# A change to a kernel

A Trainium2 kernel in raw Bass. Each change is traced through the code before it is run; then its result is given, and at the end why.

## The inputs

From the reference program:

~~~python
kernel_name = 'mk_xattn_ffn_d1_seqx_r2_2a8f8b'
~~~

The reference program's inputs, by name, type and shape:

~~~text
x: float32 [32, 256, 512]
ctx_1024: float32 [32, 256, 512]
mask_SxS2_bk0: bool [256, 256]
L0_xattn_wq: float32 [512, 512]
L0_xattn_bq: float32 [512]
L0_xattn_wk: float32 [512, 512]
L0_xattn_bk: float32 [512]
L0_xattn_wv: float32 [512, 512]
L0_xattn_bv: float32 [512]
L0_xattn_wo: float32 [512, 512]
L0_xattn_bo: float32 [512]
L0_ffn_w_gate: float32 [512, 8]
L0_ffn_c_fc: float32 [8, 512, 1536]
L0_ffn_c_proj: float32 [8, 768, 512]
~~~

## The kernel

This version passes the check below. Parts that the changes do not touch are left out, as marked.

~~~python
import concourse.bass as bass
from concourse import mybir
F32 = mybir.dt.float32
F32R = mybir.dt.float32r
I32 = mybir.dt.int32
U32 = mybir.dt.uint32
U8 = mybir.dt.uint8
ALU = mybir.AluOpType
ACT = mybir.ActivationFunctionType
X_AXIS = mybir.AxisListType.X
P = 128
BATCH, SEQ, D = 32, 256, 512
HEADS, DK = 16, 32
TILES = SEQ // P
DC = D // P
HPC = P // DK
TOKENS = BATCH * SEQ
EXPERTS, TOP_K, CAPACITY = 8, 2, 2048
# ... lines 19 to 22 left out
CHUNK = 512
CT = CHUNK // P
CHUNKS = CAPACITY // CHUNK
LN_EPS = 1e-5
MASKED = 1e9
OVER = float(1 << 20)
# ... lines 29 to 34 stand in the diff
    eng.wait_ge(sem, value)
def is_step(n, number):
    return isinstance(n, int) and n == number
def settle(eng):
    eng.nop(nofuse=True)
def attention_block(nc, x, ctx_t, mask, w_attn, b_qk, b_v, b_o, w_gate, out, xn2_rows, table):
    from contextlib import ExitStack
    x_rows = x.rearrange("(b t p) d -> b p t d", t=TILES, p=P)
    out_rows = out[0:TOKENS, :].rearrange("(b t p) d -> b p t d", t=TILES, p=P)
    xn2_out = xn2_rows[0:TOKENS, :].rearrange("(b t p) d -> b p t d", t=TILES, p=P)
    with ExitStack() as stack:
        def sb(name, shape, dt=F32):
            return stack.enter_context(nc.sbuf_tensor(name, shape, dt))
        def ps(name, shape):
            return stack.enter_context(nc.psum_tensor(name, shape, F32))
        def sem(name):
# ... lines 51 to 57 stand in the diff
        bias_v = sb("bias_v", [P, D])
        bias_o = sb("bias_o", [P, D])
        mask_u8 = sb("mask_u8", [P, TILES, SEQ], U8)
# ... lines 61 to 63 left out
        before = sb("before", [P, P])
        ones = sb("ones", [P, P])
        expert_ids = sb("expert_ids", [P, EXPERTS])
# ... lines 67 to 93 stand in the diff
        rstd = sb("rstd", [P, 2, TILES])
        logits = sb("logits", [P, TILES, EXPERTS])
# ... lines 96 to 111 left out
        scores_ps = [ps(f"scores_ps{i}", [P, TILES, SEQ]) for i in range(2)]
        probs_t_ps = [ps(f"probs_t_ps{i}", [P, TILES, SEQ]) for i in range(2)]
        attn_ps = [ps(f"attn_ps{i}", [P, 512]) for i in range(2)]
# ... lines 115 to 128 stand in the diff
        ln1_rstd = sem("ln1_rstd")
        xn_ready = sem("xn_ready")
        xt_full = sem("xt_full")
        xt_hi_done = sem("xt_hi_done")
        xt_split = sem("xt_split")
        ct_hi_done = sem("ct_hi_done")
        ct_split = sem("ct_split")
        xbo_ready = sem("xbo_ready")
# ... lines 137 to 144 stand in the diff
        exped = sem("exped")
        inverted = sem("inverted")
        normed = sem("normed")
        turned = sem("turned")
        turned_copied = sem("turned_copied")
        attended = sem("attended")
        at_hi_done = sem("at_hi_done")
        at_split = sem("at_split")
        wo_full = sem("wo_full")
        x2_ready = sem("x2_ready")
        x2_stored = sem("x2_stored")
# ... lines 156 to 160 left out
        xn2_stored = sem("xn2_stored")
        x2t_full = sem("x2t_full")
        x2t_ready = sem("x2t_ready")
        logits_full = sem("logits_full")
# ... lines 165 to 170 left out
        place_used = sem("place_used")
# ... lines 172 to 174 left out
        def steps(eng, step):
            for n in range(-2, LOOPED):
                step(n, n % 2)
            with eng.Fori(LOOPED // 2, (BATCH - 3) // 2) as j:
                step(j * 2 + 1, 1, inner=True)
# ... lines 180 to 186 stand in the diff
            @block.sync
            def _(sp):
                sp.dma_start(wg[:, :, :], w_gate).then_inc(setup_loaded, 16)
                sp.dma_start(bias_qk[:, :, :], b_qk).then_inc(setup_loaded, 16)
# ... lines 191 to 220 stand in the diff
                sp.wait_ge(xn2_stored, 16 * BATCH)
            @block.gpsimd
# ... lines 223 to 229 stand in the diff
                               channel_multiplier=0).then_inc(pool_const, 1)
                nc.gpsimd.memset(half_pow[:, :], -0.5).then_inc(pool_const, 1)
                pool.wait_ge(pool_const, 6)
                nc.gpsimd.affine_select(out=ident[:, :], in_=ident[:, :], compare_op=ALU.not_equal, fill=1.0,
                                        base=0, pattern=[[-1, P]], channel_multiplier=1).then_inc(pool_const, 1)
                nc.gpsimd.affine_select(out=before[:, :], in_=before[:, :], compare_op=ALU.is_ge, fill=1.0,
                                        base=0, pattern=[[-1, P]], channel_multiplier=1).then_inc(pool_const, 1)
# ... lines 237 to 250 left out
                def step(n, p, inner=False):
                    q = 1 - p
                    for s in range(HEADS):
                        g = n * HEADS + s
                        if (s == 0 and has(n, inner, -1)) or (s > 0 and has(n, inner, 0)):
# ... lines 256 to 258 left out
                            for t in range(TILES):
                                last = nc.gpsimd.tensor_scalar(probs[:, r, t, :], probs[:, r, t, :],
                                                               row_inv[:, r, t:t + 1], 1.0, ALU.mult, ALU.mult)
                            last.then_inc(normed, 1)
                        if 1 <= s <= DC and has(n, inner, 2):
# ... lines 264 to 275 stand in the diff
                            root(1, n, ln2_var, ln2_shift, ln2_rstd)
                        if s == 7 and has(n, inner, 0):
# ... lines 278 to 289 stand in the diff
                                pool.wait_ge(defaults_stored, 16 * (EXPERTS + 2))
                            pool.wait_ge(rec_ready, n)
                            settle(pool)
# ... lines 293 to 302 left out
                pool.wait_ge(rec_stored, 16 * TILES * TOP_K * BATCH)
            @block.scalar
            def _(act):
                def step(n, p, inner=False):
                    q = 1 - p
                    heads = has(n, inner, 0)
# ... lines 309 to 317 stand in the diff
                            need(act, wo_full, n * TILES)
                        nc.scalar.copy(at[0][:, slot, :], attn_ps[slot % 2][:, 0:SEQ]).then_inc(at_hi_done, 1)
                    for s in range(HEADS):
                        g = n * HEADS + s
                        if tail if s < LAG else heads:
# ... lines 323 to 329 stand in the diff
                            for t in range(TILES):
                                last = nc.scalar.activation(probs[:, s % 4, t, :], neg_scores[:, s % 2, t, :],
# ... lines 332 to 372 stand in the diff
            @block.vector
            def _(dve):
                nc.vector.memset(ones[:, :], 1.0).then_inc(dve_const, 1)
                nc.vector.memset(members_before[:, :], 0.0).then_inc(dve_const, 1)
                dve.wait_ge(setup_loaded, 80)
                nc.vector.tensor_copy(mask_add[:, :, :], mask_u8[:, :, :]).then_inc(dve_const, 1)
                nc.vector.tensor_scalar(bias_qk[:, 0, :], bias_qk[:, 0, :], -SCALE, None, ALU.mult).then_inc(dve_const, 1)
                dve.wait_ge(dve_const, 4)
# ... lines 381 to 396 left out
                def normalise(which, source, dst, done):
# ... lines 398 to 400 left out
                    last.then_inc(done, 1)
                def step(n, p, inner=False):
                    q = 1 - p
# ... lines 404 to 414 stand in the diff
                                                at[0][:, slot, :].bitcast(F32), ALU.subtract).then_inc(at_split, 1)
                    for s in range(HEADS):
                        g = n * HEADS + s
                        if heads:
                            dve.wait_ge(scored, g + 1)
# ... lines 420 to 427 left out
                        if (s == 0 and tail) or (s > 0 and heads):
                            r = (s - 1) % 4
# ... lines 430 to 443 stand in the diff
                            attn_lo(n * DC + (s - LAG) // HPC - 1, (s - LAG) // HPC - 1)
                        if s in (4, 5) and tail:
                            t = s - 4
# ... lines 447 to 454 stand in the diff
                            settle(dve)
                            need(dve, xn2_ready, n - 1)
                            moments_of(1, ln2_step, (n - 1) * TILES, x2, ln2_var)
                        if s == 7 and tail:
                            dve.wait_ge(ln2_rstd, n)
# ... lines 460 to 471 stand in the diff
                        if s in (11, 13) and proj:
                            t = (s - 11) // 2
# ... lines 474 to 488 stand in the diff
                            for t in range(TILES):
                                nc.vector.max(top[:, t, :], logits[:, t, :]).then_inc(route_step, 1)
                            dve.wait_ge(route_step, base + 2)
                            settle(dve)
                            for t in range(TILES):
                                nc.vector.max_index(top_at[:, t, :], top[:, t, :],
                                                    logits[:, t, :]).then_inc(route_step, 1)
# ... lines 496 to 501 left out
                            for k in range(TOP_K):
                                nc.vector.tensor_tensor(
                                    chosen[:, :, k, :],
                                    expert_ids[:, None, :].to_broadcast([P, TILES, EXPERTS]),
                                    top_id[:, :, k:k + 1].to_broadcast([P, TILES, EXPERTS]),
                                    ALU.is_equal).then_inc(route_step, 1)
# ... lines 508 to 514 stand in the diff
                                                    ALU.add).then_inc(route_step, 1)
# ... lines 516 to 518 left out
                            nc.vector.tensor_tensor(rec[:, :, :, 1].bitcast(F32), weight_exp[:, :, 0:TOP_K],
                                                    weight_inv[:, :, None].to_broadcast([P, TILES, TOP_K]),
                                                    ALU.mult).then_inc(route_step, 1)
                            nc.vector.tensor_copy(rec[:, :, :, 0], tok_ids[:, :, None].to_broadcast(
                                [P, TILES, TOP_K])).then_inc(route_step, 1)
# ... lines 524 to 533 stand in the diff
                                                    ALU.add).then_inc(place_used, 1)
                            for t in range(TILES):
                                if t:
                                    dve.wait_ge(route_step, base + 2)
                                nc.vector.tensor_tensor(members_before[:, :], members_before[:, :], member[:, t, :],
                                                        ALU.add).then_inc(route_step, 1)
                            dve.wait_ge(place_used, n)
                            nc.vector.tensor_tensor(place[:, :, :], place[:, :, :], over[:, :, :],
                                                    ALU.add).then_inc(route_step, 1)
# ... lines 543 to 548 left out
                            nc.vector.tensor_reduce(place_f[:, :, :], place_k[:, :, :, :], X_AXIS,
# ... lines 550 to 555 stand in the diff
                pe.wait_ge(pool_const, 11)
                pe.wait_ge(dve_const, 6)
                pe.wait_ge(setup_loaded, 80)
                def transposed(bank, source, t, done):
                    for c in range(DC):
                        last = nc.tensor.transpose(bank[:, c * P:(c + 1) * P], source[:, t, c * P:(c + 1) * P],
                                                   ident[:, :])
                    last.then_inc(done, 1)
                def columns(bank, i, m, matrix, rhs):
                    first = True
                    for c in range(DC):
                        for a, b in PASSES:
                            last = nc.tensor.matmul(bank[:, i * SEQ:(i + 1) * SEQ],
                                                    w_parts[a][:, matrix, c, m * P:(m + 1) * P], rhs[b][:, c, :],
# ... lines 570 to 584 stand in the diff
                    proj = has(n, inner, 1)
                    tail = has(n, inner, -1)
                    xt_rhs = [part[:, :, :] for part in xt]
                    ct_rhs = [part[:, q, :, :] for part in ct]
# ... lines 589 to 603 stand in the diff
                            need(pe, turned_copied, g - LAG - 1)
                            h = (s - LAG) % HEADS
# ... lines 606 to 611 left out
                        if tail if s <= LAG else heads:
# ... lines 613 to 618 left out
                            if h == 0:
                                pe.wait_ge(v_ready, of * TILES + TILES)
                            for u in range(TILES):
                                last = nc.tensor.matmul(attn_ps[c % 2][r:r + DK, 0:SEQ],
                                                        v[:, par, u, h * DK:(h + 1) * DK],
                                                        probs_t[:, h % 2, u, :],
                                                        start=(u == 0), stop=(u == TILES - 1))
                            last.then_inc(attended, 1)
# ... lines 627 to 703 stand in the diff
    from contextlib import ExitStack
    with ExitStack() as stack:
        def sb(name, shape, dt=F32):
            return stack.enter_context(nc.sbuf_tensor(name, shape, dt))
        def ps(name, shape):
            return stack.enter_context(nc.psum_tensor(name, shape, F32))
        def sem(name):
            return stack.enter_context(nc.semaphore(name))
# ... lines 712 to 720 left out
        xt = [sb("xe_hi", [P, 2, DC, CHUNK], F32R), sb("xe_lo", [P, 2, DC, CHUNK], F32R)]
# ... lines 722 to 741 left out
        xt_hi_done = sem("xe_hi_done")
        xt_split = sem("xe_split")
# ... lines 744 to 756 left out
        with nc.Block() as block:
# ... lines 758 to 819 left out
            def _(act):
# ... lines 821 to 839 left out
                def expert(e, final):
                    for i in range(CHUNKS):
# ... lines 842 to 854 left out
                        for t in range(CT):
# ... lines 856 to 861 left out
                            nc.scalar.activation(y[:, t, :], y_ps[t % 2][:, :], ACT.Copy,
                                                 scale=recs[:, i * CT + t, 1:2].bitcast(F32)).then_inc(y_ready, 1)
# ... lines 864 to 900 left out
            def _(pe):
# ... lines 902 to 912 left out
                def expert(e, final):
                    for i in range(CHUNKS):
                        q = e * CHUNKS + i
                        need(pe, xt_split, q * DC + DC)
                        for m in range(MC):
# ... lines 918 to 924 left out
                            for bank, half in ((a_ps[m % 2], 0), (g_ps[m % 2], GATE)):
                                first = True
                                for c in range(DC):
                                    for a, b in PASSES:
# ... lines 929 to 932 left out
                                        first = False
# ... lines 934 to 950 left out
    xn2_rows = nc.dram_tensor("xn2_rows", [TOKENS + P, D], F32, kind="Internal").ap()
# ... lines 952 to 983 left out
~~~

## The check

Each version is built for the chip and then run in the instruction-level simulator with its race detector on. The run must end, and the outputs must be finite and agree with the reference within bounds. A version can fail by a data race, a semaphore race, a deadlock, NaN or inf, wrong values, a read of memory that it has not written, or a refusal by the build. The simulator fills memory that was never written with NaN and refuses most reads of bytes that still belong to an earlier tile.

## Change 1, to the kernel above

~~~diff
--- before.py
+++ after.py
@@ -29,6 +29,9 @@
 SCALE = float(DK) ** -0.5
 LAG = 3
 PASSES = ((0, 0), (0, 1), (1, 0))
+HALVES = 2
+STACKED = 16 * len(PASSES) * HPC
+W_ORDER = (1, 0, 2, 3)
 def need(eng, sem, value):
     if isinstance(value, int) and value <= 0:
         return
@@ -51,7 +54,6 @@
             return stack.enter_context(nc.semaphore(name))
         w_hi = sb("w_hi", [P, 4, DC, D], F32R)
         w_lo = sb("w_lo", [P, 4, DC, D], F32R)
-        w_raw = sb("w_raw", [P, DC, D])
         w_parts = (w_hi, w_lo)
         wg = sb("wg", [P, DC, EXPERTS])
         bias_qk = sb("bias_qk", [P, 2, DC])
@@ -67,27 +69,30 @@
         list_base = sb("list_base", [P, TILES, EXPERTS])
         half_pow = sb("half_pow", [P, TILES])
         tok_ids = sb("tok_ids", [P, TILES])
-        zeros = sb("zeros", [P, D])
         default_rec = sb("default_rec", [P, SLOTS, 2], I32)
         xin = sb("xin", [P, 2, TILES, D])
         xn = sb("xn", [P, TILES, D])
         xt = [sb("xt_hi", [P, DC, SEQ], F32R), sb("xt_lo", [P, DC, SEQ], F32R)]
         x_bo = sb("x_bo", [P, TILES, D])
-        cin = sb("cin", [P, 2, DC, SEQ])
+        zeros = x_bo[:, 0, :]
+        cin = sb("cin", [P, DC, SEQ])
         ct = [sb("ct_hi", [P, 2, DC, SEQ], F32R), sb("ct_lo", [P, 2, DC, SEQ], F32R)]
-        qt = sb("qt", [P, 2, DC, SEQ])
-        kt = sb("kt", [P, 2, DC, SEQ])
+        qk = [sb("qk_hi", [P, 2, DC, SEQ], F32R), sb("qk_lo", [P, 2, DC, SEQ], F32R)]
+        stacks = [sb(f"{name}_stack", [len(PASSES) * DK, DC, HPC, SEQ], F32R) for name in "qk"]
         v = sb("v", [P, 2, TILES, D])
-        neg_scores = sb("neg_scores", [P, 2, TILES, SEQ])
+        scores_sb = sb("scores_sb", [P, 4, TILES, SEQ])
+        neg_scores = scores_sb[:, 0:2]
+        probs_t = scores_sb[:, 2:4]
         probs = sb("probs", [P, 4, TILES, SEQ])
-        probs_t = sb("probs_t", [P, 2, TILES, SEQ])
         low = sb("low", [P, 4, TILES])
         row_sum = sb("row_sum", [P, 4, TILES])
         row_inv = sb("row_inv", [P, 4, TILES])
         at = [sb("at_hi", [P, DC, SEQ], F32R), sb("at_lo", [P, DC, SEQ], F32R)]
-        x2 = sb("x2", [P, TILES, D])
-        xn2 = sb("xn2", [P, TILES, D])
-        x2t = sb("x2t", [P, DC, SEQ])
+        x2_xn2 = sb("x2_xn2", [P, 2, TILES, D])
+        x2, xn2 = x2_xn2[:, 0], x2_xn2[:, 1]
+        x2t = x2.rearrange("p t (c i) -> p (t c) i", i=SEQ)
+        w_raw = [a.rearrange("p a t (c i) -> p (a t c) i", i=i).rearrange("p (c j) i -> p c (j i)", j=D // i)
+                 for a, i in ((x2_xn2, D), (probs, SEQ), (v, D), (scores_sb, SEQ))]
         stats = sb("stats", [P, 2, TILES, 6])
         moments = sb("moments", [P, 2, TILES, 2])
         shifted = sb("shifted", [P, 2, TILES])
@@ -115,14 +120,14 @@
         bank_a = ps("bank_a", [P, 512])
         bank_b = ps("bank_b", [P, 512])
         setup_loaded = sem("setup_loaded")
-        w_loaded = sem("w_loaded")
+        w_loaded = [sem(f"w_loaded{i}") for i in range(4)]
         w_hi_done = sem("w_hi_done")
         w_split = sem("w_split")
         pool_const = sem("pool_const")
         dve_const = sem("dve_const")
         defaults_stored = sem("defaults_stored")
         x_loaded = [sem(f"x_loaded{i}") for i in range(2)]
-        c_loaded = [sem(f"c_loaded{i}") for i in range(2)]
+        c_loaded = sem("c_loaded")
         ln1_step = sem("ln1_step")
         ln1_var = sem("ln1_var")
         ln1_shift = sem("ln1_shift")
@@ -137,8 +142,10 @@
         q_full = sem("q_full")
         k_full = sem("k_full")
         v_full = sem("v_full")
+        qk_hi_done = [sem(f"{name}_hi_done") for name in "qk"]
         q_ready = sem("q_ready")
         k_ready = sem("k_ready")
+        stacked = [[sem(f"{name}_stacked{half}") for half in range(HALVES)] for name in "qk"]
         v_ready = sem("v_ready")
         scored = sem("scored")
         masked = sem("masked")
@@ -180,7 +187,11 @@
                 step(j * 2 + 2, 0, inner=True)
             for n in range(BATCH - 3, BATCH + 1):
                 step(n, n % 2)
+        X, Y = 0, 1
+        QK_AT = {1: (1, 0, Y), 2: (1, 1, X), 7: (0, 0, X), 9: (0, 1, Y)}
         LOOPED = 3
+        def bank_of(role, p):
+            return (bank_a, bank_b)[(role + p) % 2]
         def has(n, inner, ahead):
             return inner or 0 <= n + ahead < BATCH
         with nc.Block() as block:
@@ -191,30 +202,56 @@
                 sp.dma_start(bias_v[:, :], b_v).then_inc(setup_loaded, 16)
                 sp.dma_start(bias_o[:, :], b_o).then_inc(setup_loaded, 16)
                 sp.dma_start(mask_u8[:, :, :], mask.rearrange("(t p) k -> p t k", p=P)).then_inc(setup_loaded, 16)
-                def load(n, p):
-                    need(sp, ct_split, DC * (n - 1))
-                    sp.dma_start(cin[:, p, :, :], ctx_t[n]).then_inc(c_loaded[p], 16)
+                def load_w(i):
+                    sp.dma_start(w_raw[i], w_attn[W_ORDER[i]]).then_inc(w_loaded[i], 16)
+                def load_c(n):
+                    need(sp, ct_split, n * DC)
+                    settle(sp)
+                    sp.dma_start(cin[:, :, :], ctx_t[n]).then_inc(c_loaded, 16)
+                def load_x(n, p):
                     need(sp, xn_ready, n - 1)
                     need(sp, xbo_ready, n - 1)
+                    settle(sp)
                     sp.dma_start(xin[:, p, :, :], x_rows[n]).then_inc(x_loaded[p], 16)
+                def stack_heads(n, half):
+                    chunks = slice(half * DC // HALVES, (half + 1) * DC // HALVES)
+                    need(sp, scored, (n - 1) * HEADS + (half + 1) * HEADS // HALVES)
+                    settle(sp)
+                    for which, ready in ((1, k_ready), (0, q_ready)):
+                        sp.wait_ge(ready, n * DC + (half + 1) * DC // HALVES)
+                        for r in range(HPC):
+                            for i, parts in enumerate(PASSES):
+                                sp.dma_start(stacks[which][i * DK:(i + 1) * DK, chunks, r, :].bitcast(F32),
+                                             qk[parts[which]][r * DK:(r + 1) * DK, which, chunks, :].bitcast(F32)).then_inc(
+                                                 stacked[which][half], 16)
                 def step(n, p, inner=False):
-                    if has(n, inner, 2):
-                        load(n + 2, p)
                     if is_step(n, -2):
-                        for m in range(4):
-                            need(sp, w_split, m)
-                            sp.dma_start(w_raw[:, :, :], w_attn[m]).then_inc(w_loaded, 16)
+                        load_w(0)
+                        load_c(0)
+                        load_x(0, 0)
+                        for i in range(1, 4):
+                            load_w(i)
+                        load_c(1)
                         sp.wait_ge(pool_const, 8)
                         for e in range(EXPERTS):
                             sp.dma_start(table[e * CAPACITY:(e + 1) * CAPACITY, :].rearrange(
                                 "(p s) r -> p s r", p=P), default_rec[:, :, :]).then_inc(defaults_stored, 16)
-                        sp.dma_start(out[TOKENS:TOKENS + P, :], zeros[:, :]).then_inc(defaults_stored, 16)
-                        sp.dma_start(xn2_rows[TOKENS:TOKENS + P, :], zeros[:, :]).then_inc(defaults_stored, 16)
+                        sp.dma_start(out[TOKENS:TOKENS + P, :], zeros).then_inc(defaults_stored, 16)
+                        sp.dma_start(xn2_rows[TOKENS:TOKENS + P, :], zeros).then_inc(defaults_stored, 16)
+                        return
+                    if has(n, inner, 0):
+                        stack_heads(n, 1)
+                    if has(n, inner, 3):
+                        load_c(n + 3)
                     if has(n, inner, -1):
                         sp.wait_ge(x2_ready, n * TILES)
-                        sp.dma_start(out_rows[n - 1], x2[:, :, :]).then_inc(x2_stored, 16)
+                        sp.dma_start(out_rows[n - 1], x2).then_inc(x2_stored, 16)
                         sp.wait_ge(xn2_ready, n)
-                        sp.dma_start(xn2_out[n - 1], xn2[:, :, :]).then_inc(xn2_stored, 16)
+                        sp.dma_start(xn2_out[n - 1], xn2).then_inc(xn2_stored, 16)
+                    if has(n, inner, 2):
+                        load_x(n + 2, p)
+                    if has(n, inner, 1):
+                        stack_heads(n + 1, 0)
                 steps(sp, step)
                 sp.wait_ge(defaults_stored, 16 * (EXPERTS + 2))
                 sp.wait_ge(x2_stored, 16 * BATCH)
@@ -223,7 +260,7 @@
             def _(pool):
                 nc.gpsimd.memset(ident[:, :], 0.0).then_inc(pool_const, 1)
                 nc.gpsimd.memset(before[:, :], 0.0).then_inc(pool_const, 1)
-                nc.gpsimd.memset(zeros[:, :], 0.0).then_inc(pool_const, 1)
+                nc.gpsimd.memset(zeros, 0.0).then_inc(pool_const, 1)
                 nc.gpsimd.iota(default_rec[:, :, 0], pattern=[[0, SLOTS]], base=TOKENS,
                                channel_multiplier=1).then_inc(pool_const, 1)
                 nc.gpsimd.iota(default_rec[:, :, 1], pattern=[[0, SLOTS]], base=0,
@@ -264,12 +301,12 @@
                             c = s - 1
                             b = n + 2
                             if c == 0:
-                                pool.wait_ge(c_loaded[p], (n - p) * 8 + 32)
+                                pool.wait_ge(c_loaded, n * 16 + 48)
                                 need(pool, v_full, TILES * (n + 1))
                                 settle(pool)
-                            nc.gpsimd.tensor_copy(ct[0][:, p, c, :], cin[:, p, c, :]).then_inc(ct_hi_done, 1)
+                            nc.gpsimd.tensor_copy(ct[0][:, p, c, :], cin[:, c, :]).then_inc(ct_hi_done, 1)
                             pool.wait_ge(ct_hi_done, b * DC + c + 1)
-                            nc.gpsimd.tensor_tensor(ct[1][:, p, c, :], cin[:, p, c, :],
+                            nc.gpsimd.tensor_tensor(ct[1][:, p, c, :], cin[:, c, :],
                                                     ct[0][:, p, c, :].bitcast(F32),
                                                     ALU.subtract).then_inc(ct_split, 1)
                         if s == 6 and has(n, inner, -1):
@@ -278,12 +315,13 @@
                             pool.wait_ge(x_loaded[p], (n - p) * 8 + 16)
                             if is_step(n, 0):
                                 pool.wait_ge(setup_loaded, 80)
+                                pool.wait_ge(defaults_stored, 16 * (EXPERTS + 2))
                             need(pool, x2_ready, n * TILES)
                             settle(pool)
                             for t in range(TILES):
                                 last = nc.gpsimd.tensor_tensor(x_bo[:, t, :], xin[:, p, t, :], bias_o[:, :], ALU.add)
                             last.then_inc(xbo_ready, 1)
-                        if s == 10 and has(n, inner, 2):
+                        if s == 11 and has(n, inner, 2):
                             root(0, n + 3, ln1_var, ln1_shift, ln1_rstd)
                         if s == 15 and has(n, inner, -1):
                             if is_step(n, 1):
@@ -309,9 +347,10 @@
                     proj = has(n, inner, 1)
                     tail = has(n, inner, -1)
                     if is_step(n, -2):
-                        for m in range(4):
-                            act.wait_ge(w_loaded, 16 * (m + 1))
-                            nc.scalar.copy(w_hi[:, m, :, :], w_raw[:, :, :]).then_inc(w_hi_done, 1)
+                        for i, m in enumerate(W_ORDER):
+                            act.wait_ge(w_loaded[i], 16)
+                            nc.scalar.activation(w_hi[:, m, :, :], w_raw[i], ACT.Copy,
+                                                 scale=1.0 if m else -SCALE).then_inc(w_hi_done, 1)
                     def attn_hi(group, slot):
                         act.wait_ge(attended, group * HPC + HPC)
                         if slot == 0:
@@ -323,7 +362,7 @@
                             act.wait_ge(turned, g - LAG + 1)
                             need(act, attended, g - LAG - 1)
                             r = (s - LAG) % 2
-                            nc.scalar.copy(probs_t[:, r, :, :], probs_t_ps[r][:, :, :]).then_inc(turned_copied, 1)
+                            nc.scalar.copy(probs_t[:, r], probs_t_ps[r][:, :, :]).then_inc(turned_copied, 1)
                         if heads:
                             act.wait_ge(masked, g + 1)
                             need(act, turned, g - 3)
@@ -332,41 +371,36 @@
                                                             ACT.Exp, scale=-1.0, bias=low[:, s % 4, t:t + 1],
                                                             accum_out=row_sum[:, s % 4, t:t + 1])
                             last.then_inc(exped, 1)
-                        if s == 0 and proj:
-                            need(act, q_full, (n + 1) * 2)
-                            for t in range(TILES):
-                                act.wait_ge(xt_full, (n + 1) * TILES + t + 1)
-                                bank = (bank_a, bank_b)[t]
-                                nc.scalar.copy(xt[0][:, :, t * P:(t + 1) * P],
-                                               bank[:, :].rearrange("p (c i) -> p c i", c=DC)).then_inc(xt_hi_done, 1)
-                        for which, full, ready, dst, scale, at_slots in (
-                                (1, k_full, k_ready, kt, 1.0, (1, 3)), (0, q_full, q_ready, qt, -SCALE, (7, 9))):
-                            if s in at_slots and proj:
-                                half = at_slots.index(s)
-                                act.wait_ge(full, (n + 1) * 2 + half + 1)
-                                if half == 0:
-                                    need(act, scored, n * HEADS)
-                                if is_step(n, -1):
-                                    act.wait_ge(dve_const, 4)
-                                    act.wait_ge(setup_loaded, 80)
-                                bank = (bank_a, bank_b)[half]
-                                for i in range(2):
-                                    m = half * 2 + i
-                                    nc.scalar.activation(dst[:, q, m, :], bank[:, i * SEQ:(i + 1) * SEQ],
-                                                         ACT.Identity, scale=scale,
-                                                         bias=bias_qk[:, which, m:m + 1]).then_inc(ready, 1)
+                        if s in (0, 3) and proj:
+                            t = s // 3
+                            if t == 0:
+                                need(act, q_full, (n + 1) * 2)
+                            act.wait_ge(xt_full, (n + 1) * TILES + t + 1)
+                            nc.scalar.copy(xt[0][:, :, t * P:(t + 1) * P], bank_of((X, Y)[t], p)[:, :].rearrange(
+                                "p (c i) -> p c i", c=DC)).then_inc(xt_hi_done, 1)
+                        if s in QK_AT and proj:
+                            which, half, role = QK_AT[s]
+                            act.wait_ge((q_full, k_full)[which], (n + 1) * 2 + half + 1)
+                            need(act, stacked[which][half], (n + 1) * STACKED)
+                            if is_step(n, -1):
+                                act.wait_ge(dve_const, 4)
+                                act.wait_ge(setup_loaded, 80)
+                            for i in range(2):
+                                m = half * 2 + i
+                                nc.scalar.activation(qk[0][:, which, m, :],
+                                                     bank_of(role, p)[:, i * SEQ:(i + 1) * SEQ], ACT.Identity,
+                                                     bias=bias_qk[:, which, m:m + 1]).then_inc(qk_hi_done[which], 1)
                         if s == LAG and tail:
                             attn_hi(n * DC - 1, DC - 1)
                         if s > LAG and (s - LAG) % HPC == 0 and heads:
                             attn_hi(n * DC + (s - LAG) // HPC - 1, (s - LAG) // HPC - 1)
-                        if s == 10 and tail:
-                            need(act, logits_full, n - 1)
-                            for t in range(TILES):
-                                act.wait_ge(x2t_full, n * TILES - TILES + t + 1)
-                                bank = (bank_a, bank_b)[t]
-                                nc.scalar.copy(x2t[:, :, t * P:(t + 1) * P],
-                                               bank[:, :].rearrange("p (c i) -> p c i", c=DC)).then_inc(x2t_ready, 1)
-                        if s == 13 and tail:
+                        if s in (9, 11) and tail:
+                            t = (s - 9) // 2
+                            act.wait_ge(x2_stored, n * 16)
+                            act.wait_ge(x2t_full, n * TILES - TILES + t + 1)
+                            nc.scalar.copy(x2t[:, :, t * P:(t + 1) * P], bank_of(X, p)[:, :].rearrange(
+                                "p (c i) -> p c i", c=DC)).then_inc(x2t_ready, 1)
+                        if s == 14 and tail:
                             act.wait_ge(fall_ready, n)
                             nc.scalar.activation(weight_exp[:, :, :], fall[:, :, :], ACT.Exp).then_inc(weight_exped, 1)
                 steps(act, step)
@@ -404,11 +438,14 @@
                     heads = has(n, inner, 0)
                     proj = has(n, inner, 1)
                     tail = has(n, inner, -1)
+                    def split_w(i):
+                        m = W_ORDER[i]
+                        dve.wait_ge(w_hi_done, i + 1)
+                        nc.vector.scalar_tensor_tensor(w_lo[:, m, :, :], w_raw[i], 1.0 if m else -SCALE,
+                                                       w_hi[:, m, :, :].bitcast(F32), ALU.mult,
+                                                       ALU.subtract).then_inc(w_split, 1)
                     if is_step(n, -2):
-                        for m in range(4):
-                            dve.wait_ge(w_hi_done, m + 1)
-                            nc.vector.tensor_tensor(w_lo[:, m, :, :], w_raw[:, :, :], w_hi[:, m, :, :].bitcast(F32),
-                                                    ALU.subtract).then_inc(w_split, 1)
+                        split_w(0)
                     def attn_lo(group, slot):
                         dve.wait_ge(at_hi_done, group + 1)
                         nc.vector.tensor_tensor(at[1][:, slot, :], attn_ps[slot % 2][:, 0:SEQ],
@@ -430,14 +467,22 @@
                             dve.wait_ge(exped, g)
                             need(dve, normed, g - 4)
                             nc.vector.reciprocal(row_inv[:, r, :], row_sum[:, r, :]).then_inc(inverted, 1)
-                        if s == 0 and proj:
-                            for t in range(TILES):
-                                dve.wait_ge(xt_hi_done, (n + 1) * TILES + t + 1)
-                                bank = (bank_a, bank_b)[t]
-                                nc.vector.tensor_tensor(xt[1][:, :, t * P:(t + 1) * P],
-                                                        bank[:, :].rearrange("p (c i) -> p c i", c=DC),
-                                                        xt[0][:, :, t * P:(t + 1) * P].bitcast(F32),
-                                                        ALU.subtract).then_inc(xt_split, 1)
+                        if s in (0, 3) and proj:
+                            t = s // 3
+                            dve.wait_ge(xt_hi_done, (n + 1) * TILES + t + 1)
+                            nc.vector.tensor_tensor(xt[1][:, :, t * P:(t + 1) * P],
+                                                    bank_of((X, Y)[t], p)[:, :].rearrange("p (c i) -> p c i", c=DC),
+                                                    xt[0][:, :, t * P:(t + 1) * P].bitcast(F32),
+                                                    ALU.subtract).then_inc(xt_split, 1)
+                        if s in QK_AT and proj:
+                            which, half, role = QK_AT[s]
+                            for i in range(2):
+                                m = half * 2 + i
+                                dve.wait_ge(qk_hi_done[which], (n + 1) * DC + m + 1)
+                                nc.vector.scalar_tensor_tensor(
+                                    qk[1][:, which, m, :], bank_of(role, p)[:, i * SEQ:(i + 1) * SEQ],
+                                    bias_qk[:, which, m:m + 1], qk[0][:, which, m, :].bitcast(F32), ALU.add,
+                                    ALU.subtract).then_inc((q_ready, k_ready)[which], 1)
                         if s == LAG and tail:
                             attn_lo(n * DC - 1, DC - 1)
                         if s > LAG and (s - LAG) % HPC == 0 and heads:
@@ -447,8 +492,8 @@
                             dve.wait_ge(wo_full, n * TILES - TILES + t + 1)
                             if t == 0:
                                 dve.wait_ge(xbo_ready, n)
-                                need(dve, x2_stored, (n - 1) * 16)
-                            nc.vector.tensor_tensor(x2[:, t, :], (bank_a, bank_b)[t][:, :], x_bo[:, t, :],
+                                need(dve, logits_full, n - 1)
+                            nc.vector.tensor_tensor(x2[:, t, :], bank_of((X, Y)[t], p)[:, :], x_bo[:, t, :],
                                                     ALU.add).then_inc(x2_ready, 1)
                         if s == 5 and tail:
                             dve.wait_ge(x2_ready, n * TILES)
@@ -460,12 +505,12 @@
                             need(dve, xn2_stored, (n - 1) * 16)
                             need(dve, x2t_full, (n - 1) * TILES)
                             normalise(1, x2, xn2, xn2_ready)
-                        if s == 9 and has(n, inner, 2):
+                        if s == 10 and has(n, inner, 2):
                             dve.wait_ge(x_loaded[p], (n - p) * 8 + 32)
                             settle(dve)
                             need(dve, xn_ready, n + 2)
                             moments_of(0, ln1_step, (n + 2) * TILES, xin[:, p], ln1_var)
-                        if s == 11 and has(n, inner, 2):
+                        if s == 12 and has(n, inner, 2):
                             dve.wait_ge(ln1_rstd, n + 3)
                             need(dve, xt_full, (n + 2) * TILES)
                             normalise(0, xin[:, p], xn, xn_ready)
@@ -474,15 +519,15 @@
                             dve.wait_ge(v_full, (n + 1) * TILES + t + 1)
                             if t == 0:
                                 need(dve, attended, n * HEADS)
-                            nc.vector.tensor_tensor(v[:, q, t, :], bank_a[:, :], bias_v[:, :],
+                            nc.vector.tensor_tensor(v[:, q, t, :], bank_of(Y, p)[:, :], bias_v[:, :],
                                                     ALU.add).then_inc(v_ready, 1)
-                        if s == 12 and tail:
+                        if s == 13 and tail:
                             base = (n - 1) * ROUTE
                             dve.wait_ge(logits_full, n)
                             need(dve, rec_stored, (n - 1) * 16 * TILES * TOP_K)
                             need(dve, route_step, base)
                             need(dve, rec_ready, n - 1)
-                            nc.vector.tensor_copy(logits[:, :, :], bank_b[:, 0:TILES * EXPERTS].rearrange(
+                            nc.vector.tensor_copy(logits[:, :, :], bank_of(X, p)[:, 0:TILES * EXPERTS].rearrange(
                                 "p (t e) -> p t e", e=EXPERTS)).then_inc(logits_copied, 1)
                             dve.wait_ge(logits_copied, n)
                             settle(dve)
@@ -508,7 +553,7 @@
                             dve.wait_ge(route_step, base + 7)
                             nc.vector.tensor_tensor(member[:, :, :], chosen[:, :, 0, :], chosen[:, :, 1, :],
                                                     ALU.add).then_inc(member_ready, 1)
-                        if s == 13 and tail:
+                        if s == 14 and tail:
                             base = (n - 1) * ROUTE + 7
                             dve.wait_ge(weight_exped, n)
                             nc.vector.tensor_reduce(weight_sum[:, :], weight_exp[:, :, :], X_AXIS,
@@ -524,10 +569,10 @@
                             dve.wait_ge(route_step, base + 4)
                             nc.vector.tensor_scalar(tok_ids[:, :], tok_ids[:, :], float(SEQ), None,
                                                     ALU.add).then_inc(route_step, 1)
-                        if s == 14 and tail:
+                        if s == 15 and tail:
                             base = (n - 1) * ROUTE + 12
                             dve.wait_ge(place_full, n)
-                            places = bank_b[:, 0:TILES * EXPERTS].rearrange("p (t e) -> p t e", e=EXPERTS)
+                            places = bank_of(X, p)[:, 0:TILES * EXPERTS].rearrange("p (t e) -> p t e", e=EXPERTS)
                             nc.vector.tensor_scalar(over[:, :, :], places, float(CAPACITY), OVER, ALU.is_ge,
                                                     ALU.mult).then_inc(route_step, 1)
                             nc.vector.tensor_tensor(place[:, :, :], places, list_base[:, :, :],
@@ -550,6 +595,9 @@
                                                     ALU.add).then_inc(place_step, 1)
                             dve.wait_ge(place_step, n * 2)
                             nc.vector.tensor_copy(place_i[:, :, :], place_f[:, :, :]).then_inc(rec_ready, 1)
+                    if is_step(n, -2):
+                        for i in range(1, 4):
+                            split_w(i)
                 steps(dve, step)
             @block.tensor
             def _(pe):
@@ -570,15 +618,16 @@
                                                     start=first, stop=(c == DC - 1 and (a, b) == PASSES[-1]))
                             first = False
                     return last
-                def rows(bank, matrix, lhs, t, done):
-                    first = True
-                    for c in range(DC):
+                def rows(bank, matrix, lhs, t, done, chunks=range(DC)):
+                    first = chunks[0] == 0
+                    for c in chunks:
                         for a, b in PASSES:
                             last = nc.tensor.matmul(bank[:, :], lhs[a][:, c, t * P:(t + 1) * P],
                                                     w_parts[b][:, matrix, c, :],
                                                     start=first, stop=(c == DC - 1 and (a, b) == PASSES[-1]))
                             first = False
-                    last.then_inc(done, 1)
+                    if chunks[-1] == DC - 1:
+                        last.then_inc(done, 1)
                 def step(n, p, inner=False):
                     q = 1 - p
                     heads = has(n, inner, 0)
@@ -589,15 +638,14 @@
                     for s in range(HEADS):
                         g = n * HEADS + s
                         if heads:
-                            if s == 0:
-                                pe.wait_ge(q_ready, n * DC + DC)
-                                pe.wait_ge(k_ready, n * DC + DC)
+                            if s % (HEADS // HALVES) == 0:
+                                for which in range(2):
+                                    pe.wait_ge(stacked[which][s * HALVES // HEADS], (n + 1) * STACKED)
                             need(pe, masked, g - 1)
-                            c, r = s // HPC, (s % HPC) * DK
                             for t in range(TILES):
                                 last = nc.tensor.matmul(scores_ps[s % 2][:, t, :],
-                                                        qt[r:r + DK, p, c, t * P:(t + 1) * P],
-                                                        kt[r:r + DK, p, c, :], start=True, stop=True)
+                                                        stacks[0][:, s // HPC, s % HPC, t * P:(t + 1) * P],
+                                                        stacks[1][:, s // HPC, s % HPC, :], start=True, stop=True)
                             last.then_inc(scored, 1)
                         if tail if s < LAG else heads:
                             pe.wait_ge(normed, g - LAG + 1)
@@ -627,77 +675,85 @@
                         if s == 0 and proj:
                             pe.wait_ge(xn_ready, n + 2)
                             need(pe, v_ready, (n + 1) * TILES)
-                            transposed(bank_a, xn, 0, xt_full)
+                            transposed(bank_of(X, p), xn, 0, xt_full)
+                            if is_step(n, -1):
+                                pe.wait_ge(w_split, 1)
+                            pe.wait_ge(ct_split, (n + 2) * DC)
+                            need(pe, q_ready, (n + 1) * DC)
                             need(pe, place_used, n - 1)
-                            transposed(bank_b, xn, 1, xt_full)
-                        if s in (1, 2, 3) and proj:
-                            if s == 1:
+                            columns(bank_of(Y, p), 0, 0, 1, ct_rhs)
+                        if s == 1 and proj:
+                            columns(bank_of(Y, p), 1, 1, 1, ct_rhs).then_inc(k_full, 1)
+                        if s == 2 and proj:
+                            pe.wait_ge(xt_split, (n + 1) * TILES + 1)
+                            for i in range(2):
+                                last = columns(bank_of(X, p), i, 2 + i, 1, ct_rhs)
+                            last.then_inc(k_full, 1)
+                        if s == 3 and proj:
+                            pe.wait_ge(k_ready, (n + 1) * DC + 2)
+                            transposed(bank_of(Y, p), xn, 1, xt_full)
+                        if s == 4 and tail:
+                            pe.wait_ge(at_split, n * DC)
+                            if proj:
+                                pe.wait_ge(k_ready, (n + 1) * DC + DC)
+                            else:
+                                pe.wait_ge(v_ready, BATCH * TILES)
+                                need(pe, x2_ready, (n - 1) * TILES)
+                            rows(bank_of(X, p), 3, at, 0, wo_full)
+                        if s == 5 and tail:
+                            if proj:
+                                pe.wait_ge(xt_split, (n + 1) * TILES + 2)
+                            else:
+                                pe.wait_ge(place_used, n - 1)
+                            rows(bank_of(Y, p), 3, at, 1, wo_full)
+                        if s in (6, 7, 8, 9) and proj:
+                            m = s - 6
+                            if m == 0:
                                 if is_step(n, -1):
                                     pe.wait_ge(w_split, 4)
-                                pe.wait_ge(ct_split, (n + 2) * DC)
-                                pe.wait_ge(xt_split, (n + 1) * TILES + 1)
-                                columns(bank_a, 0, 0, 1, ct_rhs)
-                                columns(bank_a, 1, 1, 1, ct_rhs).then_inc(k_full, 1)
-                            if s == 2:
                                 pe.wait_ge(xt_split, (n + 1) * TILES + 2)
-                                columns(bank_b, 0, 2, 1, ct_rhs)
-                            if s == 3:
-                                columns(bank_b, 1, 3, 1, ct_rhs).then_inc(k_full, 1)
-                        if s in (4, 5) and tail:
-                            t = s - 4
-                            if t == 0:
-                                pe.wait_ge(at_split, n * DC)
-                            if proj:
-                                pe.wait_ge(k_ready, (n + 1) * DC + 2 * (t + 1))
-                            elif t == 0:
-                                pe.wait_ge(v_ready, BATCH * TILES)
-                                pe.wait_ge(x2t_ready, (n - 1) * TILES)
-                            else:
-                                pe.wait_ge(place_used, n - 1)
-                            rows((bank_a, bank_b)[t], 3, at, t, wo_full)
-                        if s in (6, 7, 8, 9) and proj:
-                            m = s - 6
                             if m % 2 == 0:
                                 if tail:
                                     pe.wait_ge(x2_ready, (n - 1) * TILES + m // 2 + 1)
-                                else:
-                                    pe.wait_ge(k_ready, (n + 1) * DC + m + 2)
-                            last = columns((bank_a, bank_b)[m // 2], m % 2, m, 0, xt_rhs)
+                                elif m == 0:
+                                    pe.wait_ge(k_ready, (n + 1) * DC + DC)
+                            last = columns(bank_of((X, Y)[m // 2], p), m % 2, m, 0, xt_rhs)
                             if m % 2:
                                 last.then_inc(q_full, 1)
-                        if s == 10 and tail:
+                        if s == 9 and tail:
                             pe.wait_ge(xn2_ready, n)
-                            for t in range(TILES):
-                                if proj:
-                                    pe.wait_ge(q_ready, (n + 1) * DC + 2 * (t + 1))
-                                else:
-                                    pe.wait_ge(x2_ready, (n - 1) * TILES + t + 1)
-                                transposed((bank_a, bank_b)[t], xn2, t, x2t_full)
-                        if s in (11, 13) and proj:
-                            t = (s - 11) // 2
-                            if t:
-                                pe.wait_ge(v_ready, (n + 1) * TILES + 1)
-                            elif tail:
-                                pe.wait_ge(x2t_ready, (n - 1) * TILES + 1)
+                            if proj:
+                                pe.wait_ge(q_ready, (n + 1) * DC + 2)
                             else:
-                                pe.wait_ge(q_ready, (n + 1) * DC + 2)
-                            rows(bank_a, 2, [part[:, q] for part in ct], t, v_full)
-                        if s == 12 and tail:
+                                pe.wait_ge(x2_ready, (n - 1) * TILES + 1)
+                            transposed(bank_of(X, p), xn2, 0, x2t_full)
+                        if s == 11 and tail:
+                            pe.wait_ge(x2t_ready, (n - 1) * TILES + 1)
+                            transposed(bank_of(X, p), xn2, 1, x2t_full)
+                        if s == 13 and tail:
                             pe.wait_ge(x2t_ready, n * TILES)
                             for t in range(TILES):
                                 for c in range(DC):
-                                    last = nc.tensor.matmul(bank_b[:, t * EXPERTS:(t + 1) * EXPERTS],
+                                    last = nc.tensor.matmul(bank_of(X, p)[:, t * EXPERTS:(t + 1) * EXPERTS],
                                                             x2t[:, c, t * P:(t + 1) * P], wg[:, c, :],
                                                             start=(c == 0), stop=(c == DC - 1))
                             last.then_inc(logits_full, 1)
-                        if s == 14 and tail:
+                        if s in (10, 11, 12, 13) and proj:
+                            t, half = divmod(s - 10, 2)
+                            if s == 10:
+                                pe.wait_ge(q_ready, (n + 1) * DC + DC)
+                            if s == 12:
+                                pe.wait_ge(v_ready, (n + 1) * TILES + 1)
+                            rows(bank_of(Y, p), 2, [part[:, q] for part in ct], t, v_full,
+                                 range(half * DC // 2, (half + 1) * DC // 2))
+                        if s == 15 and tail:
                             pe.wait_ge(member_ready, n)
                             for t in range(TILES):
                                 terms = [(before, member[:, t, :]), (ones, members_before[:, :])]
                                 terms += [(ones, member[:, u, :]) for u in range(t)]
                                 for i, (a, b) in enumerate(terms):
-                                    last = nc.tensor.matmul(bank_b[:, t * EXPERTS:(t + 1) * EXPERTS], a[:, :], b,
-                                                            start=(i == 0), stop=(i == len(terms) - 1))
+                                    last = nc.tensor.matmul(bank_of(X, p)[:, t * EXPERTS:(t + 1) * EXPERTS], a[:, :],
+                                                            b, start=(i == 0), stop=(i == len(terms) - 1))
                             last.then_inc(place_full, 1)
                 steps(pe, step)
 def expert_block(nc, c_fc, c_proj, out, xn2_rows, table):
~~~

### Trace

1. The hunks in order.
 - Constants `HALVES = 2`, `STACKED` = 16·3·4 = 192, and `W_ORDER`.
 - `w_raw` becomes views of `x2_xn2`, `probs`, `v` and `scores_sb`; `zeros` becomes a view of `x_bo`; `cin` loses a slot; `qt`/`kt` become `qk` hi/lo plus two 96-partition `stacks`; `x2t` becomes a view of `x2`.
 - Semaphores: `w_loaded` ×4, one `c_loaded`, new `qk_hi_done` and `stacked`.
 - `QK_AT` and `bank_of` are added.
 - SP gets reordered loads and `stack_heads`.
 - Pool: new `c_loaded` count, a `defaults_stored` wait, `root` at s 11.
 - ACT and DVE: weight split, xt at s 0/3, QK hi/lo, x2t at s 9/11, routing one slot later.
 - PE: roles X/Y, split `rows`, K=96 scores.

2. Space per partition. Large buffers: w_hi/w_lo 65536, bias_v/bias_o 4096, mask_u8 512, before/ones 1024, xin 8192, xn 4096, xt 8192, x_bo 4096, cin 4096, ct 16384, qk 16384, stacks 2·16384 = 32768, v 8192, scores_sb 8192, probs 8192, at 8192, x2_xn2 8192. The sum is 206336 bytes. `mask_add` and `ident` have hidden declarations; at plausible sizes (2048 and 512) this gives 208896. The SBUF page of the Trainium skill gives about 208 KiB usable, 212992. About 4 KiB stays for the small tiles, mostly 8 to 128 bytes each (wg, list_base, logits, stats). Those in lines 96 to 111 are hidden, so the total cannot be completed; printed sizes show no overflow.

3. View shapes. `x2_xn2` [P,2,2,512] with i=512 gives 4×512, j=1. `probs` [P,4,2,256] gives 8×256, then 4×512. `v` and `scores_sb` also give 4×512. `x2` [P,2,512] gives x2t [P,4,256]. All merges are contiguous.

4. Who overwrites the weight staging? x2: DVE writes it in step 1, after the `w_hi_done` wait and behind `wo_full`, which PE raises past its wait for `w_split` 4. probs: ACT writes after `act.wait_ge(masked, g + 1)`, which DVE raises in step 0, past the trailing `split_w(1..3)`. v: DVE writes it in step -1, after `w_hi_done` 4 and behind `v_full`, which PE raises past its wait for `w_split` 4. scores_sb: the neg_scores half is DVE's, behind `scored`, which PE also raises past `w_split` 4; the probs_t half is ACT's, behind `masked`. Every view is released.

5. Start-up deadlock? SP issues w0, c0, x0, w1..w3, then `load_c(1)` waits `ct_split` 4. Pool in step -2 waits `c_loaded` -2·16+48 = 16, which c0 supplies, and makes four splits. DVE does `split_w(0)`, moments at s 10 and normalise at s 12, then the rest. PE in step -1 asks `w_split` 1 for matrix 1, which is `W_ORDER[0]`, and `w_split` 4 only at s 6. No cycle.

6. zeros in x_bo: pool memsets it, SP waits `pool_const` 8 and stores it, and pool's first x_bo write in step 0 waits `defaults_stored` 16·10. Closed.

7. cin: `load_c(n)` waits `ct_split` n·4, so all splits of batch n-1 are complete. Pool at n waits (n+3)·16. For n=-1 that is 32, for n=0 it is 48. The looped steps 3..28 reach load 31; n=29 fails `has(...,3)`. Each wait needs exactly the loads issued.

8. Stacks. Head h uses chunk h//4 and rows (h%4)·32; the stacked products are hi·hi, hi·lo, lo·hi, so K=96 sums the three passes. Twelve DMAs of 16 give 192 per semaphore and batch. Batch n+1, half 0 waits `scored` n·16+8; half 1 waits (n+1)·16. Those cover the reads of the replaced heads. PE waits (n+1)·192 at s 0 and s 8. Could later increments meet that wait? The next DMAs need `scored` counts that PE makes only after it.

9. qk overwritten while a DMA reads it? ACT in step n waits `stacked[which][half]` ≥ (n+1)·192, the batch-n total, before writing batch n+1. DVE writes lo after `qk_hi_done`. The next DMAs wait for `k_ready`/`q_ready`, which follow those writes. Closed in both directions.

10. Scale: w for matrix 0 carries -SCALE in both hi and lo, and `bias_qk[:, 0]` is scaled already. QK lo computes (PSUM + bias) - hi with one PSUM input, legal for DVE. The DMA bitcasts both sides to F32, so no cast is requested on SP.

11. Bank X in step n: xt0 → K half 1 (after `xt_split` +1) → wo0 (`k_ready` +4) → q half 0 (`x2_ready` +1) → x2t0 (`q_ready` +2) → x2t1 (`x2t_ready` +1) → logits (`x2t_ready` n·2) → places (`member_ready` n). Bank Y: K half 0 → xt1 (`k_ready` +2) → wo1 (`xt_split` +2) → q half 1 (`x2_ready` +2) → v0 (`q_ready` +4) → v1 (`v_ready` +1). The roles swap by p: the next X waits `v_ready`, the next Y waits `q_ready` and `place_used`.

12. Ends. Step 0 has no tail: q half 0 waits `k_ready`, and q half 1 follows the `xt_split` wait at m=0. Step 31: X is bank_b, released by `v_ready` 64; Y is bank_a, released by `place_used` 30. Step 32: X is bank_a, last wo1, released by `x2_ready` 62; Y waits `place_used` 31.

13. The split `rows`: chunks 0,1 start, chunks 2,3 continue with start False and stop at c=3. Between them PE writes only other banks, so the zero region clear does not touch the partial sum.

14. x2t over x2. ACT waits `x2_stored` n·16 and `x2t_full`, which follows `xn2_ready`, hence all DVE reads of x2. The removed DVE wait on `x2_stored` is replaced by `logits_full` n-1: store → ACT copy → `x2t_ready` → logits → DVE. The chain holds.

15. A cycle in steady state? SP at n needs `ct_split` (n+3)·4 (pool s 4), `x2_ready` (DVE s 5), `xn2_ready` (s 7), `xbo_ready` n+1 (pool s 7), then q half 0 (s 7) and `scored` n·16+8. ACT s 9 needs `x2_stored`, already reachable. DVE s 10 needs the x load; pool s 11 and DVE s 12 follow. PE s 13 puts logits before v1's second half, and DVE waits for v first; both are issued. The order closes.

16. ACT evacuates i=0 then i=1 of one bank, while DVE waits only `... + m + 1` for i=0. DVE can read columns 0..255 while ACT reads 256..511 of the same bank. The PSUM page of the Trainium skill says two engines on one bank and quadrant collide even when both read. No line orders this pair. There is no data hazard, as both are reads and PE rewrites only after `k_ready`/`q_ready`. The printed check names bank conflicts, but nothing shows it counting read with read.

17. Weighing. No write is left unordered, counts match at both ends, and the views are released. The riskiest new access is x2t written over x2, closed by `act.wait_ge(x2_stored, n * 16)`. The residual doubt is the read-read bank overlap of step 16, then the hidden space. The forecast is a pass, with a bank conflict the first alternative.

Verdict before the run: it passes the check (chance of passing: 75 in 100).

### Result

The version failed with a data race.

~~~text
PsumBankConflict: PSUM bank conflict (core 0): DVE READ(bank_a) and the earlier Activation READ(bank_a) both use PSUM bank 6, partitions 0-31, and nothing orders them: the earlier instruction is Activation instruction #7 and engine DVE is only synchronized with Activation instructions through #6.
Prior Instruction I-1699 : ACT Activation out=[dt.float32r@qk_hi_set+1280:[[2048, 128], [1, 256]]] in=[dt.float32@bank_a_set+256:[[512, 128], [1, 256]], dt.float32@bias_qk_set+5:[[8, 128], [1, 1]], 1, 0] func=ActivationFunctionType.Identity  update:S[k_hi_done]++1
Current Instruction I-3093 : DVE TensorScalarPtr wait:S[k_hi_done]>=1 out=[dt.float32r@qk_lo_set+1024:[[2048, 128], [1, 256]]] in=[dt.float32@bank_a_set:[[512, 128], [1, 256]], dt.float32@bias_qk_set+4:[[8, 128], [1, 1]], dt.float32@qk_hi_set+1024:[[2048, 128], [1, 256]]] op0=AluOpType.add reverse0=False op1=AluOpType.subtract reverse1=False apply_transpose=False is_tensor_scalar_addr=False is_scalar_tensor_tensor=True is_tensor_tensor_scan=False negate_second_output=False  update:S[k_ready]++1
~~~

## Trying a fix

Step 16 found it: Activation #7 is the i=1 read of `bank_a`, while DVE's i=0 wait `k_hi_done` >= 1 covers only #6. The repair can make both DVE reads wait for both Activation reads of the half; `q_hi_done` shares the line.

~~~diff
--- before.py
+++ after.py
@@ -479,5 +479,5 @@
                             for i in range(2):
                                 m = half * 2 + i
-                                dve.wait_ge(qk_hi_done[which], (n + 1) * DC + m + 1)
+                                dve.wait_ge(qk_hi_done[which], (n + 1) * DC + half * 2 + 2)
                                 nc.vector.scalar_tensor_tensor(
                                     qk[1][:, which, m, :], bank_of(role, p)[:, i * SEQ:(i + 1) * SEQ],
~~~

The count is 2 for the first half and 4 for the second in each batch, so both Activation reads precede either DVE read. Activation issues both without waiting for DVE between them, so no cycle arises. PE still rewrites the bank only after `k_ready` or `q_ready`. Buffers and semaphore totals stay unchanged. The remaining risk is a second fault hidden by this early stop, in the stacks, the aliased buffers or left-out lines. Chance of passing: 80 in 100.

The patched version passed the check.

The run confirms that the longer wait clears the reported conflict and that nothing else stops the check; the patched version was not run on a chip. The patch cures the fault. It gives up only DVE's first read beside Activation's second on one bank, an overlap the rule forbids. One line serves both Q and K, and the wait at `i=1` now repeats the one at `i=0`.

## Why change 1 failed

The PSUM page of the Trainium skill gives the rule: two engines using one bank and quadrant must be ordered, even for reads of disjoint columns. Before the change ACT alone evacuated Q and K, so no such pair existed. The fault is not only the simulator's: the page reports measured ScalarE and VectorE read collisions on trn2, with status 1004 and mostly wrong data. This kernel's timing on a chip was not run.

The trace in hindsight. Step 16 correctly said "No line orders this pair". It then said "There is no data hazard, as both are reads", which contradicts the PSUM page cited in the same step: colliding readers mostly get wrong data.

Step 16 also said "The printed check names bank conflicts", which is false: the printed check lists a data race and does not mention banks. Its remark that "nothing shows it counting read with read" then let step 17 keep the fault only as a residual doubt and forecast a pass. That assumed a gentler checker than the rule the step had cited. The printed lines sufficed to decide it.

Step 11 tracked only PE's reuse of each bank, not the two evacuating engines against each other. The byte sum of step 2, 206336, recounts correctly. The pass of the patched version agrees with the closures in steps 5, 8, 9 and 14 in the simulator.

To carry over. When a change makes a second engine read a PSUM bank that another engine evacuates in several instructions, check that every pair of their accesses to one quadrant of the bank is ordered, one way or the other. A wait that covers the last of those instructions does this, as in the patch. Disjoint columns, or both accesses being reads, do not remove the conflict.
